# Attention stage: both batches in one unbroken pipeline, with batch 0's output tiles finished, stored and reseeded in place from the Pool queue

A Trainium2 kernel in raw Bass, reviewed for correctness before it was run.

## The reference

~~~python
import numpy as np
import jax
import jax.numpy as jnp
def _softmax(x, axis=-1):
    return jax.nn.softmax(x, axis=axis)
def _gelu(x):
    return jax.nn.gelu(x, approximate=True)
def _silu(x):
    return jax.nn.silu(x)
def _sigmoid(x):
    return jax.nn.sigmoid(x)
def _layernorm(x, axis=-1, eps=1e-05):
    m = jnp.mean(x, axis=axis, keepdims=True)
    v = jnp.var(x, axis=axis, keepdims=True)
    return (x - m) / jnp.sqrt(v + eps)
def _scatter_add(tgt, idx, src, axis=0):
    return tgt.at[idx].add(src)
def _segment_sum(src, seg, n):
    return jax.ops.segment_sum(src, seg, n)
kernel_name = 'mk_prb_d1_jaxref_r4_c44b06'
def setup_inputs(seed: int=0):
    np.random.seed(seed)
    _w = jnp.asarray
    def _L0_attn_setup():
        import jax, jax.numpy as jnp
        import numpy as np
        B, T, D = (4, 512, 256)
        H, Dh = (16, 64)
        key = jax.random.key(seed)
        ks = jax.random.split(key, 5)
        std_qkv = float(np.sqrt(2.0 / (Dh * D)))
        std_o = float(np.sqrt(2.0 / (D * Dh)))
        return {'x': jax.random.normal(ks[0], (B, T, D), dtype=jnp.float32), 'W_Q': jax.random.normal(ks[1], (H, Dh, D), dtype=jnp.float32) * std_qkv, 'b_Q': jnp.zeros((H, Dh), dtype=jnp.float32), 'W_K': jax.random.normal(ks[2], (H, Dh, D), dtype=jnp.float32) * std_qkv, 'b_K': jnp.zeros((H, Dh), dtype=jnp.float32), 'W_V': jax.random.normal(ks[3], (H, Dh, D), dtype=jnp.float32) * std_qkv, 'b_V': jnp.zeros((H, Dh), dtype=jnp.float32), 'W_O': jax.random.normal(ks[4], (H, D, Dh), dtype=jnp.float32) * std_o, 'b_O': jnp.zeros((D,), dtype=jnp.float32)}
    _L0_attn_in = _L0_attn_setup()
    def _L0_ffn_setup():
        import jax, jax.numpy as jnp
        import numpy as np
        E, K, H, I, SI = (32, 8, 256, 128, 512)
        CAP = 512
        LIMIT = 7.0
        SCALE = 2.5
        B, S = (2, 512)
        key = jax.random.key(seed)
        ks = jax.random.split(key, 8)
        s = 0.02
        return {'hidden_states': jax.random.normal(ks[0], (B, S, H), jnp.float32), 'router_weight': jax.random.normal(ks[1], (E, H), jnp.float32) * s, 'e_score_correction_bias': jnp.zeros((E,), jnp.float32), 'gate_up_proj': jax.random.normal(ks[2], (E, 2 * I, H), jnp.float32) * s, 'down_proj': jax.random.normal(ks[3], (E, H, I), jnp.float32) * s, 'shared_gate': jax.random.normal(ks[4], (SI, H), jnp.float32) * s, 'shared_up': jax.random.normal(ks[5], (SI, H), jnp.float32) * s, 'shared_down': jax.random.normal(ks[6], (H, SI), jnp.float32) * s}
    _L0_ffn_in = _L0_ffn_setup()
    _d = {'L0_attn_x': _L0_attn_in['x'], 'L0_attn_W_Q': _L0_attn_in['W_Q'], 'L0_attn_b_Q': _L0_attn_in['b_Q'], 'L0_attn_W_K': _L0_attn_in['W_K'], 'L0_attn_b_K': _L0_attn_in['b_K'], 'L0_attn_W_V': _L0_attn_in['W_V'], 'L0_attn_b_V': _L0_attn_in['b_V'], 'L0_attn_W_O': _L0_attn_in['W_O'], 'L0_attn_b_O': _L0_attn_in['b_O'], 'L0_ffn_router_weight': _L0_ffn_in['router_weight'], 'L0_ffn_e_score_correction_bias': _L0_ffn_in['e_score_correction_bias'], 'L0_ffn_gate_up_proj': _L0_ffn_in['gate_up_proj'], 'L0_ffn_down_proj': _L0_ffn_in['down_proj'], 'L0_ffn_shared_gate': _L0_ffn_in['shared_gate'], 'L0_ffn_shared_up': _L0_ffn_in['shared_up'], 'L0_ffn_shared_down': _L0_ffn_in['shared_down']}
    _x0 = _d['L0_attn_x']
    _d['L0_attn_x'] = jax.random.normal(jax.random.fold_in(jax.random.key(seed), 1), (2, 2048, 256), dtype=_x0.dtype)
    del _x0
    return _d
def reference(L0_attn_x, L0_attn_W_Q, L0_attn_b_Q, L0_attn_W_K, L0_attn_b_K, L0_attn_W_V, L0_attn_b_V, L0_attn_W_O, L0_attn_b_O, L0_ffn_router_weight, L0_ffn_e_score_correction_bias, L0_ffn_gate_up_proj, L0_ffn_down_proj, L0_ffn_shared_gate, L0_ffn_shared_up, L0_ffn_shared_down):
    def _L0_attn_ref(x, W_Q, b_Q, W_K, b_K, W_V, b_V, W_O, b_O):
        import jax, jax.numpy as jnp
        import numpy as np
        B, T, D = (4, 512, 256)
        H, Dh = (16, 64)
        Q = jnp.einsum('btd,hkd->bthk', x, W_Q) + b_Q
        K = jnp.einsum('btd,hkd->bthk', x, W_K) + b_K
        V = jnp.einsum('btd,hkd->bthk', x, W_V) + b_V
        d_head = W_Q.shape[1]
        scores = jnp.einsum('bqhk,bshk->bhqs', Q, K) / jnp.sqrt(jnp.asarray(d_head, x.dtype))
        attn = jax.nn.softmax(scores, axis=-1)
        out_h = jnp.einsum('bhqs,bshk->bqhk', attn, V)
        return jnp.einsum('bqhk,hdk->bqd', out_h, W_O) + b_O
    def _L0_ffn_ref(hidden_states, router_weight, e_score_correction_bias, gate_up_proj, down_proj, shared_gate, shared_up, shared_down):
        import jax, jax.numpy as jnp
        import numpy as np
        E, K, H, I, SI = (32, 8, 256, 128, 512)
        CAP = 512
        LIMIT = 7.0
        SCALE = 2.5
        B, S = (2, 512)
        b, s, _ = hidden_states.shape
        T = b * s
        x = hidden_states.reshape(T, H)
        logits = x.astype(jnp.float32) @ router_weight.astype(jnp.float32).T
        scores = jax.nn.sigmoid(logits)
        _, idx = jax.lax.top_k(scores + e_score_correction_bias, K)
        w = jnp.take_along_axis(scores, idx, axis=1)
        w = w / (w.sum(-1, keepdims=True) + 1e-20) * SCALE
        e_flat = idx.reshape(-1)
        onehot = jax.nn.one_hot(e_flat, E, dtype=jnp.int32)
        pos = jnp.cumsum(onehot, axis=0) - onehot
        pos = jnp.take_along_axis(pos, e_flat[:, None], axis=1)[:, 0]
        keep = pos < CAP
        slot = jnp.where(keep, e_flat * CAP + pos, E * CAP)
        tok = jnp.arange(T * K) // K
        buf = jnp.zeros((E * CAP + 1, H), x.dtype).at[slot].set(x[tok])
        xe = buf[:E * CAP].reshape(E, CAP, H)
        gu = jnp.einsum('ech,eoh->eco', xe, gate_up_proj)
        g, u = (gu[..., :I], gu[..., I:])
        g = jnp.minimum(g, LIMIT)
        u = jnp.clip(u, -LIMIT, LIMIT)
        h = jax.nn.silu(g) * u
        ye = jnp.einsum('eci,ehi->ech', h, down_proj)
        yp = ye.reshape(E * CAP, H)[jnp.minimum(slot, E * CAP - 1)]
        yp = jnp.where(keep[:, None], yp, 0.0) * w.reshape(-1)[:, None]
        routed = jax.ops.segment_sum(yp, tok, num_segments=T).reshape(b, s, H)
        shared = jax.nn.silu(hidden_states @ shared_gate.T) * (hidden_states @ shared_up.T) @ shared_down.T
        return routed + shared
    x = L0_attn_x
    xn = _layernorm(x, axis=-1)
    x = x + _L0_attn_ref(xn, L0_attn_W_Q, L0_attn_b_Q, L0_attn_W_K, L0_attn_b_K, L0_attn_W_V, L0_attn_b_V, L0_attn_W_O, L0_attn_b_O) + _L0_ffn_ref(xn, L0_ffn_router_weight, L0_ffn_e_score_correction_bias, L0_ffn_gate_up_proj, L0_ffn_down_proj, L0_ffn_shared_gate, L0_ffn_shared_up, L0_ffn_shared_down)
    return x
_drawn_inputs = setup_inputs
def setup_inputs(seed=0):
    import zlib
    import numpy as np
    out = dict(_drawn_inputs(seed))
    spreads = {'L0_attn_b_Q': (0.0, 2.0),
     'L0_attn_b_K': (0.0, 2.0),
     'L0_attn_b_V': (0.0, 2.0),
     'L0_attn_b_O': (0.0, 1.339),
     'L0_ffn_e_score_correction_bias': (0.0, 0.8)}
    factors = {'L0_attn_W_Q': 42.611,
     'L0_attn_W_K': 34.998,
     'L0_attn_W_V': 36.1,
     'L0_ffn_router_weight': 8.0,
     'L0_ffn_gate_up_proj': 8.0,
     'L0_ffn_down_proj': 8.0,
     'L0_ffn_shared_gate': 8.0,
     'L0_ffn_shared_up': 8.0,
     'L0_ffn_shared_down': 8.0}
    for name, (base, spread) in spreads.items():
        noise = np.random.default_rng([zlib.crc32(name.encode()), seed]).standard_normal(out[name].shape)
        drawn = base * np.exp(spread * noise) if base else spread * noise
        out[name] = jnp.asarray(drawn.astype(out[name].dtype))
    for name, factor in factors.items():
        out[name] = (out[name] * factor).astype(out[name].dtype)
    return out
~~~

## The kernel before

This version passed the check below.

Parts that the change does not touch are left out, as marked.

~~~python
from contextlib import ExitStack
import concourse.bass as bass
from concourse import mybir
F32 = mybir.dt.float32
F32R = mybir.dt.float32r
BF16 = mybir.dt.bfloat16
U32 = mybir.dt.uint32
ALU = mybir.AluOpType
ACT = mybir.ActivationFunctionType
AX = mybir.AxisListType
P = 128
B, T, D = 2, 2048, 256
TOK = B * T
NT = TOK // P
DK = D // P
H, DH = 16, 64
E, K = 32, 8
I, SI = 128, 512
CAP = 512
LIMIT, SCALE, EPS = 7.0, 2.5, 1e-5
CH = 512
NC = TOK // CH
TPC = CH // P
NS = T // P
SLOTS = E * CAP
# ... lines 26 to 34 left out
class Memory:
    def __init__(self, nc, stack, tag):
        self.nc, self.stack, self.tag = nc, stack, tag
    def sb(self, name, shape, dt=F32):
        return self.stack.enter_context(self.nc.sbuf_tensor(f"{self.tag}_{name}", shape, dt))
    def ps(self, name, shape, dt=F32):
        return self.stack.enter_context(self.nc.psum_tensor(f"{self.tag}_{name}", shape, dt))
    def sem(self, name):
        return self.stack.enter_context(self.nc.semaphore(f"{self.tag}_{name}"))
    def sems(self, name, n):
        return [self.sem(f"{name}{i}") for i in range(n)]
def project_and_route(nc, io, scr, keep):
    with ExitStack() as stack:
# ... lines 48 to 126 left out
        base_stored = m.sem("base_stored")
        sp_waits, pool_waits = m.sem("sp_waits"), m.sem("pool_waits")
        block = stack.enter_context(nc.Block())
        XG = NT // 4
        ZR = SLOTS // P // 4
        N_WEIGHTS = 12
# ... lines 133 to 136 left out
        def _(sp):
# ... lines 138 to 141 left out
            for dst, src in ((wr, io["wr"]), (wq, io["wq"]), (wk, io["wk"]), (wv, io["wv"]), (wg, io["wg"]),
                             (wu, io["wu"]), (wd, io["wd"])):
                sp.dma_start(dst[:, :, :], src).then_inc(weights_loaded, 16)
            sp.dma_start(bq[:, :], io["bq"]).then_inc(weights_loaded, 16)
            sp.dma_start(bk[:, :], io["bk"]).then_inc(weights_loaded, 16)
            sp.dma_start(bv[:, :], io["bv"].partition_broadcast(P)).then_inc(weights_loaded, 16)
            sp.dma_start(bo[:, :], io["bo"].partition_broadcast(P)).then_inc(weights_loaded, 16)
            sp.dma_start(eb[:, :], io["eb"].partition_broadcast(P)).then_inc(weights_loaded, 16)
            sp.wait_ge(zero_made, 1)
            for g in range(ZR):
                sp.dma_start(scr["xbuf"].rearrange("(g p r) d -> g p (r d)", p=P, r=4)[g], zeros[:, :]
                             ).then_inc(zero_stored, 16)
            sp.dma_start(scr["ye"][SLOTS:SLOTS + P, :], zeros[:, 0:D]).then_inc(zero_stored, 16)
            def store_qk(c):
                for n, u, is_key, pair in qk_units(c):
                    dst = scr["k" if is_key else "q"]
                    wait_apart(sp, qk_lo, n + 1, sp_waits)
                    for part, src in ((0, part_hi), (1, part_lo)):
                        sp.dma_start(dst[part, pair * P:(pair + 1) * P, bass.ds(c * CH, CH)],
# ... lines 161 to 163 left out
            for t in range(NT):
                for half in range(2):
                    n = 2 * t + half
                    wait_apart(sp, v_lo, n + 1, sp_waits)
                    sp.dma_start(scr["v"][half * 8:half * 8 + 8, :, t, :].rearrange("h p c -> p h c"),
                                 v_parts[:, half, :, :, :].rearrange("p h a c -> p h (a c)").bitcast(F32)
                                 ).then_inc(v_stored[half], 16)
            with sp.Fori(0, NC) as c:
                wait_apart(sp, base_done, c + 1, sp_waits)
                sp.dma_start(scr["base"][:, bass.ds(c * TPC, TPC), :], base[:, :, :]).then_inc(base_stored, 16)
            for n in range(4):
                sp.wait_ge(qk_stored[n], NC * H // 4 * 32)
# ... lines 176 to 179 left out
        @block.gpsimd
        def _(pool):
            ident, n = keep["ident"], 0
            nc.gpsimd.memset(ident[:, :], 0.0)
            nc.gpsimd.memset(earlier[:, :], 1.0)
            nc.gpsimd.memset(onesb[:, :], 1.0)
            nc.gpsimd.memset(minus_half[:, :], -0.5).then_inc(pool_step, 1)
            pool.wait_ge(pool_step, 1)
            nc.gpsimd.affine_select(out=ident[:, :], in_=ident[:, :], compare_op=ALU.not_equal, fill=1.0,
                                    base=0, pattern=[[-1, P]], channel_multiplier=1)
# ... lines 190 to 193 left out
            for g in range(4):
                tiles = slice(g * XG, (g + 1) * XG)
                wait_apart(pool, moments_done, g + 1, pool_waits)
                nc.gpsimd.tensor_scalar(veps[:, tiles], moments[:, tiles, 1], EPS, None, ALU.add
                                        ).then_inc(pool_step, 1)
                wait_apart(pool, pool_step, g + 2, pool_waits)
                nc.gpsimd.tensor_tensor(rstd[:, tiles], veps[:, tiles], minus_half[:, tiles], ALU.pow
                                        ).then_inc(rstd_done, 1)
            pool.wait_ge(index_done, 1)
            pool.wait_ge(zero_stored, (ZR + 1) * 16)
            def scatter(i):
                for q in range(2):
                    wait_apart(pool, scattered[q], i * (K * 16), pool_waits)
                    nc.gpsimd.tensor_copy(stage_i[:, q, :], keep["index"][:, bass.ds(2 * i + q, 1), :]
                                          .rearrange("p a k -> p (a k)"))
                    nc.gpsimd.tensor_copy(stage_x[:, q, :], xn[:, bass.ds(2 * i + q, 1), :]
                                          .rearrange("p a d -> p (a d)")).then_inc(staged, 1)
                    wait_apart(pool, staged, 2 * i + q + 1, pool_waits)
                    for k in range(K):
                        nc.gpsimd.indirect_dma_start(
# ... lines 214 to 220 left out
            for q in range(2):
                pool.wait_ge(scattered[q], NT // 2 * K * 16)
        @block.scalar
        def _(act):
# ... lines 225 to 254 left out
        def _(dve):
# ... lines 256 to 317 left out
            link(last)
            rows = ta[:, 0:K, :].rearrange("p k e -> p (k e)")
            flat = top[:, :, :].rearrange("p t k -> p (t k)")
            link(nc.vector.tensor_scalar(rows, flat, 0.0, float(SLOTS + 1), ALU.is_equal, ALU.mult))
            nc.vector.scalar_tensor_tensor(out=keep["index"][:, :, :].rearrange("p t k -> p (t k)"), in0=rows,
                                           scalar=-1.0, in1=flat, op0=ALU.add, op1=ALU.add
                                           ).then_inc(index_done, 1)
            dve.wait_ge(index_done, 1)
            for k in range(K):
                link(nc.vector.tensor_tensor(ta[:, :, :], key[:, :, :],
                                             top[:, :, k:k + 1].to_broadcast([P, NT, E]), ALU.is_equal))
                link(nc.vector.tensor_tensor(tb[:, :, :], ta[:, :, :], weight[:, :, :], ALU.mult))
                nc.vector.tensor_reduce(keep["gain"][:, :, k:k + 1], tb[:, :, :], AX.X, ALU.add)
            link(nc.vector.tensor_tensor(x_sb[:, :, :], x_sb[:, :, :],
                                         bo[:, :].unsqueeze(1).to_broadcast([P, NT, D]), ALU.add))
            def qk_low(c):
                for n, u, is_key, pair in qk_units(c):
                    bias = (bk if is_key else bq)[:, pair:pair + 1]
                    dve.wait_ge(qk_hi, n + 1)
                    nc.vector.scalar_tensor_tensor(out=part_lo[:, u % 4, :], in0=ps[:, 4 + u % 4, :], scalar=bias,
                                                   in1=part_hi[:, u % 4, :].bitcast(F32), op0=ALU.add,
                                                   op1=ALU.subtract).then_inc(qk_lo, 1)
            with dve.Fori(0, NC) as c:
# ... lines 341 to 346 left out
            for n in range(2 * NT):
                dve.wait_ge(v_ready, n + 1)
                wait_pos(dve, v_lo, n - 1)
                nc.vector.tensor_tensor(v_sum[:, n % 2, :], ps[:, n % 4, :],
                                        bv[:, (n % 2) * 512:(n % 2 + 1) * 512], ALU.add).then_inc(v_summed, 1)
                if n:
                    v_low(n - 1)
            v_low(2 * NT - 1)
            def shared(c):
# ... lines 356 to 363 left out
                for h in range(2):
                    last = nc.vector.tensor_tensor(base[:, 2 * h:2 * h + 2, :],
                                                   ps[:, 4 + h, :].rearrange("p (t d) -> p t d", d=D),
                                                   x_sb[:, bass.ds(c * TPC + 2 * h, 2), :], ALU.add)
                last.then_inc(base_done, 1)
            shared(0)
# ... lines 370 to 372 left out
        def _(pe):
# ... lines 374 to 403 left out
            def qk(c):
                for n, u, is_key, pair in qk_units(c):
                    w = wk if is_key else wq
                    wait_pos(pe, qk_lo, n - 3)
                    for k in range(DK):
# ... lines 409 to 446 left out
def run_experts(nc, io, scr, keep):
    with ExitStack() as stack:
        m = Memory(nc, stack, "ex")
        ps = m.ps("ps", [P, 8, CH])
        CT = CAP // P
# ... lines 452 to 460 left out
        ye = m.sb("ye", [P, 2, CT, D])
        loaded = m.sems("loaded", 2)
        turned = m.sem("turned")
        xeT_done = m.sem("xeT_done")
# ... lines 465 to 471 left out
        ye_done = m.sem("ye_done")
        stored = m.sems("stored", 2)
        sp_waits, pool_waits = m.sem("sp_waits"), m.sem("pool_waits")
        block = stack.enter_context(nc.Block())
        @block.sync
        def _(sp):
            def load(i):
                for q in range(2):
                    e = 2 * i + q
                    wait_apart(sp, turned, 2 * i + q - 1, sp_waits)
                    wait_apart(sp, gu_ready, 2 * i + q - 1, sp_waits)
                    wait_apart(sp, dn_kept, 2 * i + q - 1, sp_waits)
                    sp.dma_start(xe[:, q, :, :], scr["xbuf"][bass.ds(e * CAP, CAP), :]
                                 .rearrange("(t p) d -> p t d", p=P)).then_inc(loaded[q], 16)
                    sp.dma_start(gu[:, q, :, :], io["gu"][bass.ds(e, 1), :, :, :]
                                 .rearrange("a p k o -> p (a k) o")).then_inc(loaded[q], 16)
                    sp.dma_start(dn[:, q, :], io["dn"][bass.ds(e, 1), :, :]
                                 .rearrange("a p d -> p (a d)")).then_inc(loaded[q], 16)
            load(0)
            with sp.Fori(1, E // 2) as i:
                load(i)
        @block.gpsimd
        def _(pool):
            def store(i):
                for q in range(2):
                    e = 2 * i + q
                    wait_apart(pool, ye_done, 2 * i + q + 1, pool_waits)
                    pool.dma_start(scr["ye"][bass.ds(e * CAP, CAP), :].rearrange("(t p) d -> p t d", p=P),
                                   ye[:, q, :, :]).then_inc(stored[q], 16)
            with pool.Fori(0, E // 2) as i:
                store(i)
            for q in range(2):
                pool.wait_ge(stored[q], E // 2 * 16)
        @block.scalar
        def _(act):
            def turn(i, q):
                n = 2 * i + q
                act.wait_ge(turned, n + 1)
                nc.scalar.copy(xeT[:, q, :, :], ps[:, 2 * q:2 * q + 2, :]).then_inc(xeT_done, 1)
            def down(i, q):
                n = 2 * i + q
                act.wait_ge(down_ready, n + 1)
                wait_pos(act, stored[q], i * 16)
                nc.scalar.copy(ye[:, q, :, :].rearrange("p t d -> p (t d)"),
                               ps[:, 2 * q:2 * q + 2, :].rearrange("p b c -> p (b c)")).then_inc(ye_done, 1)
# ... lines 517 to 520 left out
            for q in range(2):
                turn(0, q)
                silu(0, q)
            def both(i):
                for q in range(2):
                    turn(i, q)
                    down(i - 1, q)
                    silu(i, q)
# ... lines 529 to 553 left out
        def _(pe):
            def turn(i, q):
                pe.wait_ge(loaded[q], i * 48 + 48)
                wait_pos(pe, ye_done, 2 * i + q - 3)
# ... lines 558 to 579 left out
            for q in range(2):
                turn(0, q)
                gate_up(0, q)
            def both(i):
                for q in range(2):
                    turn(i, q)
                    pe.wait_ge(xeT_done, 2 * i + q + 1)
                    down(i - 1, q)
# ... lines 588 to 593 left out
GT = 4
TILES = T // P
GROUPS = TILES // GT
PV_LAG = GT + 1
OUT_LAG = 2 * GT + 1
LAST = OUT_LAG + TILES
BANK = (4, 5, 7, 7)
FREED = (4, 4, 3, 1)
OUT_BANK = 4
BACK = (1, 1, 1, 2)
def attend(nc, io, scr, keep):
    with ExitStack() as stack:
        m = Memory(nc, stack, "at")
        ps = m.ps("ps", [P, 8, CH])
        q_hh = m.sb("q_hh", [P, 2, CH], F32R)
        q_ll = m.sb("q_ll", [P, 2, CH], F32R)
        k_hl = m.sb("k_hl", [P, 2, T], F32R)
        v_hl = m.sb("v_hl", [P, NS, P], F32R)
        wo = m.sb("wo", [P, 2, D])
        prob = m.sb("prob", [P, 2, T])
        pT_hi = m.sb("pT_hi", [P, 2, NS, CH], F32R)
        pT_lo = m.sb("pT_lo", [P, 2, NS, CH], F32R)
        oT = m.sb("oT", [P, 2, CH])
        acc = m.sb("acc", [P, TILES, D])
        half_max = m.sb("half_max", [P, 2, 2])
        neg_max = m.sb("neg_max", [P, 2])
        half_sum = m.sb("half_sum", [P, TILES, 2])
        total = m.sb("total", [P, TILES])
        inv = m.sb("inv", [P, TILES])
        g_index = m.sb("g_index", [P, K], U32)
        g_gain = m.sb("g_gain", [P, K])
        rows = m.sb("rows", [P, 4, D])
        rest = m.sb("rest", [P, D])
        rest_t = m.sb("rest_t", [P, D])
        q_loaded = m.sems("q_loaded", 2)
        k_loaded = m.sems("k_loaded", 2)
        v_loaded = m.sems("v_loaded", GT)
        wo_loaded = m.sems("wo_loaded", 2)
        scored = m.sem("scored")
        max_step = m.sem("max_step")
        max_done = m.sem("max_done")
        exp_done = m.sem("exp_done")
        turned = m.sem("turned")
        high_done = m.sem("high_done")
        low_done = m.sem("low_done")
        pv_done = m.sem("pv_done")
        oT_done = m.sem("oT_done")
        sum_step = m.sem("sum_step")
        inv_done = m.sem("inv_done")
        projected = m.sem("projected")
        cleared = m.sem("cleared")
        added = m.sem("added")
        rest_loaded = m.sem("rest_loaded")
        finished = m.sem("finished")
        stored = m.sem("stored")
        g_staged = m.sem("g_staged")
        g_base = m.sem("g_base")
        gathered = m.sem("gathered")
        g_step = m.sem("g_step")
        g_stored = m.sem("g_stored")
        sp_waits, pool_waits = m.sem("sp_waits"), m.sem("pool_waits")
        block = stack.enter_context(nc.Block())
        def slots(b, h):
            head = b * H + h
            whole = isinstance(h, int)
            for s in range(LAST if whole and h == H - 1 else TILES):
                tile = head * TILES + s
                back = [(s - 1) // GT, (s - PV_LAG) // GT, (s - OUT_LAG) // GT]
                turn = not (whole and h == 0) or s >= 1
                late = not (whole and h == 0) or s >= 2
                pv = not (whole and h == 0) or s >= PV_LAG
                out = not (whole and h == 0) or s >= OUT_LAG
                yield dict(
                    s=s, head=head, tile=tile, scores=s < TILES, turn=turn and s <= TILES,
                    late=late and s <= TILES + 1,
                    pv=(head * GROUPS + back[1], back[1] % 2, (s - PV_LAG) % GT)
                    if pv and s < PV_LAG + TILES else None,
                    out=(head * GROUPS + back[2], back[2] % GROUPS, (s - OUT_LAG) % GT, s < OUT_LAG)
                    if out and s < OUT_LAG + TILES else None)
        def over_heads(eng, body):
            for b in range(B):
                for s in slots(b, 0):
                    body(b, 0, s)
                with eng.Fori(1, H - 1) as h:
                    for s in slots(b, h):
                        body(b, h, s)
                for s in slots(b, H - 1):
                    body(b, H - 1, s)
        @block.sync
        def _(sp):
            def load_q(b, h, g):
                group = (b * H + h) * GROUPS + g
                wait_apart(sp, scored, 2 * GT * (group - 1), sp_waits)
                for part, dst in ((0, q_hh), (1, q_ll)):
                    src = scr["q"][part, bass.ds(h * DH, DH), b * T + g * CH:b * T + (g + 1) * CH]
                    for rows_ in (slice(0, DH), slice(DH, P)):
                        sp.dma_start(dst[rows_, g % 2, :].bitcast(F32), src).then_inc(q_loaded[g % 2], 16)
            def load_k(b, h, side):
                head = b * H + h
                wait_apart(sp, scored, 2 * ((head - 1) * TILES + (side + 1) * TILES // 2), sp_waits)
                for part in range(2):
                    sp.dma_start(k_hl[part * DH:(part + 1) * DH, side, :].bitcast(F32),
                                 scr["k"][part, bass.ds(h * DH, DH), b * T:(b + 1) * T]).then_inc(k_loaded[side], 16)
            def load_v(b, h, quarter):
                wait_apart(sp, pv_done, GT * ((b * H + h) * GROUPS - 1) + quarter + 1, sp_waits)
                tiles = slice(quarter * GT, (quarter + 1) * GT)
                sp.dma_start(v_hl[:, tiles, :].bitcast(F32),
                             scr["v"][bass.ds(h, 1), :, b * NS + quarter * GT:b * NS + (quarter + 1) * GT, :]
                             .rearrange("a p t c -> p (a t) c")).then_inc(v_loaded[quarter], 16)
            def load_wo(b, h, side):
                wait_apart(sp, projected, (b * H + h) * TILES - TILES // 2 * (1 - side), sp_waits)
                sp.dma_start(wo[:, side, :], io["wo"][bass.ds(h, 1), :, :].rearrange("a p d -> p (a d)")
                             ).then_inc(wo_loaded[side], 16)
            def head_loads(b, h, following):
                load_q(b, h, 1)
                load_k(b, h, 1)
                load_wo(b, h, 0)
                for quarter in range(GT):
                    load_v(b, h, quarter)
                load_q(b, h, 2)
                load_q(b, h, 3)
                load_wo(b, h, 1)
                if following is not None:
                    load_k(*following, 0)
                    load_q(*following, 0)
            def finish_batch(b):
                for t in range(TILES):
                    n = b * TILES + t
                    wait_apart(sp, finished, n, sp_waits)
                    wait_apart(sp, g_stored, 16 * (n + 1), sp_waits)
                    sp.dma_start(rest_t[:, :], scr["rest"][:, n, :]).then_inc(rest_loaded, 16)
                    wait_apart(sp, finished, n + 1, sp_waits)
                    sp.dma_start(io["out"][n * P:(n + 1) * P, :], acc[:, t, :]).then_inc(stored, 16)
            load_k(0, 0, 0)
            load_q(0, 0, 0)
            for b in range(B):
                head_loads(b, 0, (b, 1))
                with sp.Fori(1, H - 1) as h:
                    head_loads(b, h, (b, h + 1))
                head_loads(b, H - 1, (b + 1, 0) if b + 1 < B else None)
                finish_batch(b)
            sp.wait_ge(stored, B * TILES * 16)
        @block.gpsimd
        def _(pool):
            def gather(n, k):
                nc.gpsimd.indirect_dma_start(
                    out=rows[:, k % 4, :], out_offset=None, in_=scr["ye"][:, :],
                    in_offset=bass.IndirectOffsetOnAxis(ap=g_index[:, k:k + 1], axis=0),
                    bounds_check=SLOTS, oob_is_err=True).then_inc(gathered, 16)
            with pool.Fori(0, NT) as n:
                nc.gpsimd.tensor_copy(g_index[:, :], keep["index"][:, bass.ds(n, 1), :]
                                      .rearrange("p a k -> p (a k)"))
                nc.gpsimd.tensor_copy(g_gain[:, :], keep["gain"][:, bass.ds(n, 1), :]
                                      .rearrange("p a k -> p (a k)")).then_inc(g_staged, 1)
                pool.dma_start(rest[:, :], scr["base"][:, bass.ds(n, 1), :].rearrange("p a d -> p (a d)")
                               ).then_inc(g_base, 16)
                wait_apart(pool, g_staged, n + 1, pool_waits)
                for r in range(2):
                    for k in range(4 * r, 4 * r + 4):
                        gather(n, k)
                    if r == 0:
                        wait_apart(pool, g_base, n * 16 + 16, pool_waits)
                    wait_apart(pool, gathered, n * (K * 16) + (r + 1) * 64, pool_waits)
                    for k in range(4):
                        nc.gpsimd.tensor_scalar(rows[:, k, :], rows[:, k, :], g_gain[:, 4 * r + k:4 * r + k + 1],
                                                None, ALU.mult).then_inc(g_step, 1)
                        wait_apart(pool, g_step, n * (2 * K) + 8 * r + 2 * k + 1, pool_waits)
                        nc.gpsimd.tensor_tensor(rest[:, :], rest[:, :], rows[:, k, :], ALU.add).then_inc(g_step, 1)
                        wait_apart(pool, g_step, n * (2 * K) + 8 * r + 2 * k + 2, pool_waits)
                pool.dma_start(scr["rest"][:, bass.ds(n, 1), :].rearrange("p a d -> p (a d)"), rest[:, :]
                               ).then_inc(g_stored, 16)
                wait_apart(pool, g_stored, n * 16 + 16, pool_waits)
        @block.tensor
        def _(pe):
            def transpose(s, unit):
                n = (s["tile"] - BACK[unit]) * GT + unit
                if unit % 2 == 0:
                    pe.wait_ge(exp_done, 2 * s["tile"] - 1 + unit // 2)
                wait_pos(pe, low_done, n + 1 - FREED[unit])
                if BANK[unit] == OUT_BANK and s["out"]:
                    wait_pos(pe, added, s["out"][0] * GT + s["out"][2])
                for j in range(GT):
                    t = unit * GT + j
                    last = nc.tensor.transpose(ps[:, BANK[unit], j * P:(j + 1) * P],
                                               prob[:, (s["s"] - BACK[unit]) % 2, t * P:(t + 1) * P], keep["ident"][:, :])
                last.then_inc(turned, 1)
            def score(s, half):
                i, head = s["s"], s["head"]
                g, j, side = i // GT, i % GT, i // (TILES // 2)
                if half == 0 and j == 0:
                    pe.wait_ge(q_loaded[g % 2], 64 * (head * 2 + g // 2) + 64)
                if half == 0 and i % (TILES // 2) == 0:
                    pe.wait_ge(k_loaded[side], 32 * head + 32)
                wait_pos(pe, exp_done, 2 * s["tile"] - 1 + half)
                for c in (2 * half, 2 * half + 1):
                    for q, first in ((q_hh, True), (q_ll, False)):
                        last = nc.tensor.matmul(ps[:, c, :], q[:, g % 2, j * P:(j + 1) * P],
                                                k_hl[:, side, c * CH:(c + 1) * CH],
                                                start=first, stop=not first)
                last.then_inc(scored, 1)
            def times_v(s, first, last_):
                group, parity, quarter = s["pv"]
                if first == 0:
                    pe.wait_ge(low_done, group * (GT * GT) + (GT - 1) * GT + quarter + 1)
                    pe.wait_ge(v_loaded[quarter],
                               16 * (s["head"] + (1 if s["s"] >= PV_LAG and s["s"] < TILES + PV_LAG else 0)))
                    if quarter == 0:
                        wait_pos(pe, oT_done, group)
                for t in range(quarter * GT + first, quarter * GT + last_):
                    for part in (pT_hi, pT_lo):
                        last = nc.tensor.matmul(ps[:, 6, :], v_hl[:, t, :], part[:, parity, t, :],
                                                start=(t == 0 and part is pT_hi),
                                                stop=(t == NS - 1 and part is pT_lo))
                if last_ == GT:
                    last.then_inc(pv_done, 1)
            def project(s):
                group, g, j, behind = s["out"]
                n = group * GT + j
                if j == 0:
                    pe.wait_ge(oT_done, group + 1)
                    pe.wait_ge(wo_loaded[g // 2], 16 * (s["head"] + (0 if behind else 1)))
                wait_pos(pe, added, n)
                if s["turn"]:
                    pe.wait_ge(low_done, (s["tile"] - 1) * GT + 1)
                nc.tensor.matmul(ps[:, OUT_BANK, 0:D], oT[:, g % 2, j * P:(j + 1) * P], wo[:, g // 2, :],
                                 start=True, stop=True).then_inc(projected, 1)
            def body(b, h, s):
                if s["scores"]:
                    score(s, 0)
                if s["late"]:
                    transpose(s, 3)
                if s["turn"]:
                    transpose(s, 0)
                if s["scores"]:
                    score(s, 1)
                if s["turn"]:
                    transpose(s, 1)
                    transpose(s, 2)
                if s["pv"]:
                    times_v(s, 0, GT)
                if s["out"]:
# ... lines 835 to 837 left out
        def _(act):
# ... lines 839 to 844 left out
            def exponent(s, half):
# ... lines 846 to 849 left out
                nc.scalar.activation(prob[:, i % 2, half * 1024:(half + 1) * 1024],
                                     ps[:, 2 * half:2 * half + 2, :].rearrange("p b c -> p (b c)"),
                                     ACT.Exp, bias=neg_max[:, i % 2:i % 2 + 1], scale=DH ** -0.5,
                                     accum_out=half_sum[:, i % TILES, half:half + 1]).then_inc(exp_done, 1)
            def body(b, h, s):
                if s["late"]:
                    high(s, 3)
                if s["turn"]:
                    for unit in range(3):
                        high(s, unit)
                if s["scores"]:
                    exponent(s, 0)
                    exponent(s, 1)
                if s["pv"] and s["pv"][2] == GT - 1:
                    group, parity, _ = s["pv"]
                    act.wait_ge(pv_done, GT * (group + 1))
                    wait_pos(act, projected, GT * (group - 1))
                    nc.scalar.copy(oT[:, parity, :], ps[:, 6, :]).then_inc(oT_done, 1)
            over_heads(act, body)
        @block.vector
        def _(dve):
            def low(s, unit):
                i = s["s"] - BACK[unit]
                n = (s["tile"] - BACK[unit]) * GT + unit
                dve.wait_ge(high_done, n + 1)
                where = (slice(None), i // GT % 2, slice(unit * GT, (unit + 1) * GT), slice(i % GT * P, (i % GT + 1) * P))
                nc.vector.tensor_tensor(pT_lo[where], ps[:, BANK[unit], :].rearrange("p (t c) -> p t c", c=P),
                                        pT_hi[where].bitcast(F32), ALU.subtract).then_inc(low_done, 1)
            def maximum(s, half):
                i, tile = s["s"], s["tile"]
                dve.wait_ge(scored, 2 * tile + half + 1)
                nc.vector.tensor_reduce(half_max[:, i % 2, half:half + 1], ps[:, 2 * half:2 * half + 2, :],
                                        AX.XY, ALU.max).then_inc(max_step, 1)
                if half == 1:
                    dve.wait_ge(max_step, 2 * tile + 2)
                    wait_pos(dve, exp_done, 2 * (tile - 1))
                    nc.vector.tensor_scalar(neg_max[:, i % 2:i % 2 + 1], half_max[:, i % 2, 0:1],
                                            half_max[:, i % 2, 1:2], -(DH ** -0.5), ALU.max, ALU.mult
                                            ).then_inc(max_done, 1)
            def body(b, h, s):
                i, tile, head = s["s"], s["tile"], s["head"]
                first = isinstance(h, int) and h == 0
                if first and i == 0:
                    wait_pos(dve, stored, 16 * b * TILES)
                    nc.vector.memset(acc[:, :, :], 0.0).then_inc(cleared, 1)
                if s["scores"]:
                    maximum(s, 0)
                if s["late"]:
                    low(s, 3)
                if s["scores"]:
                    maximum(s, 1)
                if s["turn"]:
                    for unit in range(3):
                        low(s, unit)
                if s["out"]:
                    group, g, j, behind = s["out"]
                    n, t = group * GT + j, g * GT + j
                    dve.wait_ge(projected, n + 1)
                    if j == 0:
                        dve.wait_ge(inv_done, group + 1)
                    if first and i == OUT_LAG:
                        dve.wait_ge(cleared, b + 1)
                    wait_pos(dve, added, n - TILES // 2 + 1)
                    nc.vector.scalar_tensor_tensor(out=acc[:, t, :], in0=ps[:, OUT_BANK, 0:D], scalar=inv[:, t:t + 1],
                                                   in1=acc[:, t, :], op0=ALU.mult, op1=ALU.add
                                                   ).then_inc(added, 1)
                if s["pv"] and s["pv"][2] == 0:
                    group = s["pv"][0]
                    g = (s["s"] - PV_LAG) // GT % GROUPS
                    tiles = slice(g * GT, (g + 1) * GT)
                    dve.wait_ge(exp_done, 2 * GT * (group + 1))
                    nc.vector.tensor_tensor(total[:, tiles], half_sum[:, tiles, 0], half_sum[:, tiles, 1], ALU.add
                                            ).then_inc(sum_step, 1)
                    dve.wait_ge(sum_step, group + 1)
                    nc.vector.reciprocal(inv[:, tiles], total[:, tiles]).then_inc(inv_done, 1)
                if isinstance(h, int) and h == H - 1 and i == LAST - 1:
                    dve.wait_ge(added, (b + 1) * H * TILES)
                    for t in range(TILES):
                        n = b * TILES + t
                        dve.wait_ge(rest_loaded, 16 * (n + 1))
                        nc.vector.tensor_tensor(acc[:, t, :], acc[:, t, :], rest_t[:, :], ALU.add
                                                ).then_inc(finished, 1)
            over_heads(dve, body)
def build(nc, io):
    scr = {
        "xbuf": nc.dram_tensor("xbuf", (SLOTS, D), F32, kind="Internal").ap(),
        "ye": nc.dram_tensor("ye", (SLOTS + P, D), F32, kind="Internal").ap(),
        "q": nc.dram_tensor("q_parts", (2, H * DH, TOK), F32, kind="Internal").ap(),
        "k": nc.dram_tensor("k_parts", (2, H * DH, TOK), F32, kind="Internal").ap(),
        "v": nc.dram_tensor("v_parts", (H, P, NT, P), F32, kind="Internal").ap(),
        "base": nc.dram_tensor("base", (P, NT, D), F32, kind="Internal").ap(),
        "rest": nc.dram_tensor("rest", (P, NT, D), F32, kind="Internal").ap(),
    }
    with ExitStack() as stack:
        m = Memory(nc, stack, "keep")
        keep = {
            "ident": m.sb("ident", [P, P]),
            "index": m.sb("index", [P, NT, K], U32),
            "gain": m.sb("gain", [P, NT, K]),
        }
        project_and_route(nc, io, scr, keep)
        run_experts(nc, io, scr, keep)
        attend(nc, io, scr, keep)
def kernel(**inputs):
    import numpy as np
    import concourse.bacc as bacc
    from concourse.bass_utils import run_bass_kernel_spmd
    a = {n: np.asarray(v) for n, v in inputs.items()}
    def halves(w):
# ... lines 959 to 979 left out
    nc = bacc.Bacc("TRN2", target_bir_lowering=False, num_devices=1)
    arrays, io = {}, {}
    for name, v in laid.items():
        v = np.ascontiguousarray(v)
        arrays[f"in_{name}"] = v
        io[name] = nc.dram_tensor(f"in_{name}", v.shape, mybir.dt.from_np(v.dtype), kind="ExternalInput").ap()
    io["out"] = nc.dram_tensor("out", (TOK, D), F32, kind="ExternalOutput").ap()
    build(nc, io)
    r = run_bass_kernel_spmd(nc, [arrays], core_ids=[0])
    return r.results[0]["out"].reshape(B, T, D)
~~~

## The change

The attention pipeline used to drain at the end of each batch, where a separate pass added the residual and MoE rows and stored the output. The change lets batch 1's first head follow batch 0's last head as any head follows another. As each tile of batch 0 gets its last head, the vector engine adds its `rest` rows. The Pool queue then stores the tile and refills the same `acc` slot with batch 1's `rest` rows, so batch 1 accumulates onto them and is stored directly. The separate `rest_t` buffer becomes a view of the gather rows.

~~~diff
--- before.py
+++ after.py
@@ -623,9 +623,9 @@
         g_index = m.sb("g_index", [P, K], U32)
         g_gain = m.sb("g_gain", [P, K])
         rows = m.sb("rows", [P, 4, D])
         rest = m.sb("rest", [P, D])
-        rest_t = m.sb("rest_t", [P, D])
+        rest_t = rows[:, 0:2, :]
         q_loaded = m.sems("q_loaded", 2)
         k_loaded = m.sems("k_loaded", 2)
         v_loaded = m.sems("v_loaded", GT)
         wo_loaded = m.sems("wo_loaded", 2)
@@ -642,11 +642,13 @@
         inv_done = m.sem("inv_done")
         projected = m.sem("projected")
         cleared = m.sem("cleared")
         added = m.sem("added")
-        rest_loaded = m.sem("rest_loaded")
+        rest_loaded = m.sems("rest_loaded", 2)
         finished = m.sem("finished")
         stored = m.sem("stored")
+        restarted = m.sem("restarted")
+        out_stored = m.sem("out_stored")
         g_staged = m.sem("g_staged")
         g_base = m.sem("g_base")
         gathered = m.sem("gathered")
         g_step = m.sem("g_step")
@@ -654,16 +656,16 @@
         sp_waits, pool_waits = m.sem("sp_waits"), m.sem("pool_waits")
         block = stack.enter_context(nc.Block())
         def slots(b, h):
             head = b * H + h
-            whole = isinstance(h, int)
-            for s in range(LAST if whole and h == H - 1 else TILES):
+            opens = b == 0 and isinstance(h, int) and h == 0
+            for s in range(LAST if b == B - 1 and isinstance(h, int) and h == H - 1 else TILES):
                 tile = head * TILES + s
                 back = [(s - 1) // GT, (s - PV_LAG) // GT, (s - OUT_LAG) // GT]
-                turn = not (whole and h == 0) or s >= 1
-                late = not (whole and h == 0) or s >= 2
-                pv = not (whole and h == 0) or s >= PV_LAG
-                out = not (whole and h == 0) or s >= OUT_LAG
+                turn = not opens or s >= 1
+                late = not opens or s >= 2
+                pv = not opens or s >= PV_LAG
+                out = not opens or s >= OUT_LAG
                 yield dict(
                     s=s, head=head, tile=tile, scores=s < TILES, turn=turn and s <= TILES,
                     late=late and s <= TILES + 1,
                     pv=(head * GROUPS + back[1], back[1] % 2, (s - PV_LAG) % GT)
@@ -715,25 +717,20 @@
                 load_wo(b, h, 1)
                 if following is not None:
                     load_k(*following, 0)
                     load_q(*following, 0)
-            def finish_batch(b):
-                for t in range(TILES):
-                    n = b * TILES + t
-                    wait_apart(sp, finished, n, sp_waits)
-                    wait_apart(sp, g_stored, 16 * (n + 1), sp_waits)
-                    sp.dma_start(rest_t[:, :], scr["rest"][:, n, :]).then_inc(rest_loaded, 16)
-                    wait_apart(sp, finished, n + 1, sp_waits)
-                    sp.dma_start(io["out"][n * P:(n + 1) * P, :], acc[:, t, :]).then_inc(stored, 16)
             load_k(0, 0, 0)
             load_q(0, 0, 0)
             for b in range(B):
                 head_loads(b, 0, (b, 1))
                 with sp.Fori(1, H - 1) as h:
                     head_loads(b, h, (b, h + 1))
                 head_loads(b, H - 1, (b + 1, 0) if b + 1 < B else None)
-                finish_batch(b)
-            sp.wait_ge(stored, B * TILES * 16)
+            for t in range(TILES):
+                sp.wait_ge(added, (B * H - 1) * TILES + t + 1)
+                sp.dma_start(io["out"][(NT - TILES + t) * P:(NT - TILES + t + 1) * P, :], acc[:, t, :]
+                             ).then_inc(out_stored, 16)
+            sp.wait_ge(out_stored, TILES * 16)
         @block.gpsimd
         def _(pool):
             def gather(n, k):
                 nc.gpsimd.indirect_dma_start(
@@ -762,8 +759,17 @@
                         wait_apart(pool, g_step, n * (2 * K) + 8 * r + 2 * k + 2, pool_waits)
                 pool.dma_start(scr["rest"][:, bass.ds(n, 1), :].rearrange("p a d -> p (a d)"), rest[:, :]
                                ).then_inc(g_stored, 16)
                 wait_apart(pool, g_stored, n * 16 + 16, pool_waits)
+            for t in range(2):
+                pool.dma_start(rest_t[:, t, :], scr["rest"][:, t, :]).then_inc(rest_loaded[t], 16)
+            for t in range(TILES):
+                pool.wait_ge(finished, t + 1)
+                pool.dma_start(io["out"][t * P:(t + 1) * P, :], acc[:, t, :]).then_inc(stored, 16)
+                if t + 2 < TILES:
+                    pool.dma_start(rest_t[:, t % 2, :], scr["rest"][:, t + 2, :]).then_inc(rest_loaded[t % 2], 16)
+                pool.wait_ge(stored, 16 * (t + 1))
+                pool.dma_start(acc[:, t, :], scr["rest"][:, TILES + t, :]).then_inc(restarted, 16)
         @block.tensor
         def _(pe):
             def transpose(s, unit):
                 n = (s["tile"] - BACK[unit]) * GT + unit
@@ -888,10 +894,9 @@
                                             ).then_inc(max_done, 1)
             def body(b, h, s):
                 i, tile, head = s["s"], s["tile"], s["head"]
                 first = isinstance(h, int) and h == 0
-                if first and i == 0:
-                    wait_pos(dve, stored, 16 * b * TILES)
+                if first and b == 0 and i == 0:
                     nc.vector.memset(acc[:, :, :], 0.0).then_inc(cleared, 1)
                 if s["scores"]:
                     maximum(s, 0)
                 if s["late"]:
@@ -906,14 +911,21 @@
                     n, t = group * GT + j, g * GT + j
                     dve.wait_ge(projected, n + 1)
                     if j == 0:
                         dve.wait_ge(inv_done, group + 1)
-                    if first and i == OUT_LAG:
-                        dve.wait_ge(cleared, b + 1)
+                    if first and b == 0 and i == OUT_LAG:
+                        dve.wait_ge(cleared, 1)
+                    if first and b == 1 and i >= OUT_LAG:
+                        dve.wait_ge(restarted, 16 * (t + 1))
                     wait_pos(dve, added, n - TILES // 2 + 1)
                     nc.vector.scalar_tensor_tensor(out=acc[:, t, :], in0=ps[:, OUT_BANK, 0:D], scalar=inv[:, t:t + 1],
                                                    in1=acc[:, t, :], op0=ALU.mult, op1=ALU.add
                                                    ).then_inc(added, 1)
+                    if isinstance(head, int) and (head - behind + 1) == H:
+                        dve.wait_ge(rest_loaded[t % 2], 16 * (t // 2 + 1))
+                        dve.wait_ge(added, n + 1)
+                        nc.vector.tensor_tensor(acc[:, t, :], acc[:, t, :], rest_t[:, t % 2, :], ALU.add
+                                                ).then_inc(finished, 1)
                 if s["pv"] and s["pv"][2] == 0:
                     group = s["pv"][0]
                     g = (s["s"] - PV_LAG) // GT % GROUPS
                     tiles = slice(g * GT, (g + 1) * GT)
@@ -921,15 +933,8 @@
                     nc.vector.tensor_tensor(total[:, tiles], half_sum[:, tiles, 0], half_sum[:, tiles, 1], ALU.add
                                             ).then_inc(sum_step, 1)
                     dve.wait_ge(sum_step, group + 1)
                     nc.vector.reciprocal(inv[:, tiles], total[:, tiles]).then_inc(inv_done, 1)
-                if isinstance(h, int) and h == H - 1 and i == LAST - 1:
-                    dve.wait_ge(added, (b + 1) * H * TILES)
-                    for t in range(TILES):
-                        n = b * TILES + t
-                        dve.wait_ge(rest_loaded, 16 * (n + 1))
-                        nc.vector.tensor_tensor(acc[:, t, :], acc[:, t, :], rest_t[:, :], ALU.add
-                                                ).then_inc(finished, 1)
             over_heads(dve, body)
 def build(nc, io):
     scr = {
         "xbuf": nc.dram_tensor("xbuf", (SLOTS, D), F32, kind="Internal").ap(),
~~~

## The check

The check is the build for the chip, then a run in the instruction-level simulator with its race detector on. The run must end, and the outputs must be finite and agree with the reference within bounds. The ways it can end:

A. it passes
B. a data race: two accesses to the same memory (SBUF, PSUM or DRAM) that nothing orders, a PSUM bank conflict among them
C. a semaphore race: a wait that different increments can meet, or an increment or clear that is not ordered with a wait and can change what the wait sees
D. deadlock or hang: instructions wait on each other for ever, whether the build finds the cycle, the simulator stops, or the run times out
E. NaN or inf turns up in an output or on the way
F. wrong values: finite, but they differ from the reference by more than the check allows
G. a read of memory that was never written or still holds another tile's data, or an access out of bounds
H. the build refuses the kernel: no space, an operand or instruction that the hardware rules do not allow, or a check of the builder such as low-precision accumulation
I. the chip stops the program with an error

## The review, before the run

**Pipeline seam.** `opens` is true only for head 0, so head 16 runs all 16 slots with its predecessor's tail. At s=0, `out` gives group 64-3=61, j=3, so n=247 and t=7, which is head 15's tile 7. The parities of `prob`, `pT_*` and `oT` follow as between any two heads. The SP loads use the continuous head index: `load_wo` for head 16, side 0, needs `projected` 248, which PE reaches at slot 0 with operands already loaded. Safe.

**Finish condition.** `(head - behind + 1) == H` selects head 15 with s>=9 (t=0..6) and head 16 with s<9 (t=7..15). That gives 16 `finished` increments in tile order. `dve.wait_ge(added, n + 1)` orders the add after the accumulation. Safe.

**`rest_t` over `rows`.** Pool has waited the last `g_step` and `g_stored` before the first load. Each refill follows `finished` t+1, so it follows the DVE read and the wait on that parity's `rest_loaded`. Each of the two semaphores has one DMA in flight. Safe.

**`stored`, `out_stored`, final stores.** Pool waits `stored` to 16*(t+1) before the next store. SP waits `added` at 496+t+1, the last write of each tile, and then waits the full 256 of `out_stored`. Safe.

**Deadlock, space, shapes.** Pool needs nothing from DVE until `finished`. All 16 `finished` increments come before DVE's first wait on `restarted`. SBUF use falls and three semaphores are added. Slicing a view of `rows` gives [128, 256], as before. No cycle or refusal found.

**`restarted`, waits against increments.** Pool issues 16 loads, `pool.dma_start(acc[:, t, :], scr["rest"][:, TILES + t, :]).then_inc(restarted, 16)`, on one semaphore. It never waits on `restarted` before issuing the next. The waits between them are on `finished` and `stored`.

DVE first waits at head 16, i=9, with `dve.wait_ge(restarted, 16 * (t + 1))`, so 16 for t=0. By then all 16 `finished` increments have been given, so Pool may have issued many refills. If two refills were in flight together, sixteen counts could come from tile 0's load, from tile 1's, or from a mixture. The Trainium skill's DMA page ("DMA: Bandwidth & Descriptors") states that DMAs on one queue are not ordered in completion, and that two in flight on one semaphore can satisfy a wait meant for the first. Seven waits (16 to 112) would then be exposed. Other staged loads here avoid this with `sems(...)` lists or a wait for the full total; `rest_loaded` was itself split in two by this change.

**`restarted`, missing waits.** The guard `first and b == 1 and i >= OUT_LAG` covers i=9..15, so t=0..6 only. Head 16's tiles 7..15 are accumulated in slots 0..8 of h=1, inside the `Fori`, where `first` is false. Nothing there waits for 128..256. DVE's other waits there (`projected`, `inv_done`, `added`) are not on Pool's DMAs. The accumulation into `acc[:, 15, :]` at least is therefore unordered with the refill, and with the Pool store that reads the old tile. A finish at slot 8 and an accumulation 16 slots later probably give right numbers in time, but no semaphore orders the refill between them.

**Which comes first.** The first wait on `restarted` executes in head 16, slot 9. The unguarded access to tile 7 comes in head 17, slot 0. A detector that examines semaphore increments stops at the wait. One that treats a queue's DMAs as completing in order would pass it and report the memory race on `acc`.

**Numerics.** Batch 1 starts from `rest` instead of adding it last, which only reorders float32 additions.

The place that deserves the least trust is `restarted`: one count for 16 loads, waited on piecemeal and only for seven tiles.

A 4%, B 39%, C 51%, D 2%, E 0.5%, F 1%, G 1%, H 1%, I 0.5%.

Forecast: C.

## The result

The version failed with a data race.

~~~text
RaceCondition: Single-core race (core 0)
READ(at_acc) without proper synchronization with prior op WRITE(at_acc) that updates at_restarted to 224, but this READ only waited on at_restarted >= 208. The prior op is SDMA packets on SWDGE queue 0 (qPoolDynamic) engines 0,1,2,3,4,5,6,7,8,9,10,11,12,13,14,15 (#651 on engine 0).
Prior Instruction I-3524 :  PL DMACopy wait:S[at_stored]>=224 out=[dt.float32@at_acc_set+3328:[[4096, 128], [1, 256]]] in=[dt.float32@rest_set+7424:[[8192, 128], [1, 256]]] queue=qPoolDynamic mode=Copy oob_is_err=True cce_op=AluOpType.bypass single_packet=False ant_dge_precooked=False  update:S[at_restarted]+=16
Current Instruction I-12537 : DVE TensorScalarPtr wait:S[at_added]>=R[DVE_tmp_12534] out=[dt.float32@at_acc_set+3328:[[4096, 128], [1, 256]]] in=[dt.float32@at_ps_set+2048:[[4096, 128], [1, 256]], dt.float32@at_inv_set+13:[[16, 128], [1, 1]], dt.float32@at_acc_set+3328:[[4096, 128], [1, 256]]] op0=AluOpType.mult reverse0=False op1=AluOpType.add reverse1=False apply_transpose=False is_tensor_scalar_addr=False is_scalar_tensor_tensor=True is_tensor_tensor_scan=False negate_second_output=False  update:S[at_added]++1
~~~

## The repair

A later version passed the same check. Against the failing version:

~~~diff
--- before.py
+++ after.py
@@ -909,19 +909,19 @@
                 if s["out"]:
                     group, g, j, behind = s["out"]
                     n, t = group * GT + j, g * GT + j
                     dve.wait_ge(projected, n + 1)
                     if j == 0:
                         dve.wait_ge(inv_done, group + 1)
                     if first and b == 0 and i == OUT_LAG:
                         dve.wait_ge(cleared, 1)
                     if first and b == 1 and i >= OUT_LAG:
-                        dve.wait_ge(restarted, 16 * (t + 1))
+                        dve.wait_ge(restarted, 16 * (t + 1 if i < TILES - 1 else TILES))
                     wait_pos(dve, added, n - TILES // 2 + 1)
                     nc.vector.scalar_tensor_tensor(out=acc[:, t, :], in0=ps[:, OUT_BANK, 0:D], scalar=inv[:, t:t + 1],
                                                    in1=acc[:, t, :], op0=ALU.mult, op1=ALU.add
                                                    ).then_inc(added, 1)
                     if isinstance(head, int) and (head - behind + 1) == H:
                         dve.wait_ge(rest_loaded[t % 2], 16 * (t // 2 + 1))
                         dve.wait_ge(added, n + 1)
                         nc.vector.tensor_tensor(acc[:, t, :], acc[:, t, :], rest_t[:, t % 2, :], ALU.add
                                                 ).then_inc(finished, 1)
~~~

## Why

The fault is a guard that stops too early. Pool refills all 16 tiles of `acc` with `pool.dma_start(acc[:, t, :], scr["rest"][:, TILES + t, :]).then_inc(restarted, 16)`. The vector engine waits for these loads only under `if first and b == 1 and i >= OUT_LAG:`. `first` needs a Python `h == 0`, and OUT_LAG is 9, so the waits sit in slots 9 to 15 of head 16. They cover t = 0 to 6 with values 16 to 112.

Head 16's other nine tiles are accumulated in slots 0 to 8 of the following head. Those slots lie in the `Fori` body, where `first` is false and no wait on `restarted` is issued. The remaining waits there (`projected`, `inv_done`, `added`) are met by the tensor engine's and the vector engine's own work and do not wait for the refills of tiles 13 to 15.

The message fits one of these tiles:

- The write has `out` at element 3328, which is 13 * 256, so it fills tile 13. It waits `S[at_stored]>=224`, which is 16 * 14, and raises `at_restarted` to 224.
- The reader is the `scalar_tensor_tensor` that accumulates tile 13. It uses `at_inv_set+13` and PSUM offset 2048, which is bank 4.
- Its wait on `at_added` compares with a register, which fits the `Fori` body. Counting slots, (6 - 9) // 4 % 4 = 3 and (6 - 9) % 4 = 1, so t = 13 is reached in slot 6, on the first trip for head 17. The message does not name the trip.

The tool says the reader had waited on `at_restarted >= 208`, although the largest wait in the code is 112. No other engine waits on `restarted`. A likely reading is that another wait of head 16 proves 13 refills: the one on `rest_loaded[1]` for tile 15, whose load Pool issues on the same queue after refill 12 and before refill 13. That would cover tiles 0 to 12 and make tile 13 the first uncovered access, as reported. The output does not confirm this.

The repair changes one line: `dve.wait_ge(restarted, 16 * (t + 1 if i < TILES - 1 else TILES))`. In slot 15 of head 16 the vector engine now waits for 256, the full count of all 16 loads. All later vector instructions follow that wait in the queue, so tiles 6 to 15 are ordered after every refill. Each refill follows its tile's store through `pool.wait_ge(stored, 16 * (t + 1))`, so the store's read is ordered as well. For these tiles the repair is a cure. It adds no cycle: all 16 `finished` increments are given by slot 8, before this wait.

The waits for tiles 0 to 5 stay at 16 to 96, on one semaphore. The repaired version passes with them, so this check does not object to these waits, at least in these runs. The final stores, the `rest_t` view and the split `rest_loaded` are unchanged by the repair and play no part in the fault.

## On a chip

The fault can do harm on a chip: nothing orders the accumulation of tiles 13 to 15 with the refill, so a late refill would overwrite head 16's contribution and give wrong output with no error. This rests on the code; about one head of work (16 slots) lies between a tile's finish and that accumulation, and nothing shown measures whether a refill would ever be that late.

## The review in hindsight

The review found the cause but chose another letter. Its paragraph "`restarted`, missing waits" states the gap: the guard covers t = 0 to 6, and tiles 7 to 15 are accumulated inside the `Fori` with no wait on `restarted`. It gave B 39% and forecast C at 51%.

The step that went wrong is the weight put on "A detector that examines semaphore increments stops at the wait." The sentence after it names the outcome that came. The forecast assumed that nothing orders one refill's counts before the next refill, and so that the check would reject a piecemeal wait; Pool's wait on `stored`, for a store queued behind the earlier refill, does order them. The repaired version passes with six such waits left in.

The code did settle the missing waits: nothing that the vector engine waits for covers the refills of tiles 13 to 15. That fault was certain from the code and deserved a larger share.

The review rightly placed the first unguarded access at tile 7, in head 17, slot 0. The tool named tile 13, with a credit of 208 that no wait in the code asks for.

## What to carry to other kernels

When a pipeline is made continuous across a boundary, list every tile of the first unit after it and find the slot in which each is consumed. A guard written for one iteration can miss the tail that spills into the next, for example inside a hardware loop where a static condition is false. Where per-tile waits cannot reach into the loop, check whether the consuming engine waits for the full total before the loop; such a wait holds back that engine's later instructions, so other engines that touch the data need their own check. A passing check with piecemeal waits on a shared DMA semaphore does not show that those waits are sound on a chip.
